# A change to a kernel

A Trainium2 kernel in raw Bass. Each change is traced through the code before it is run; then its result is given, and at the end why.

## The inputs

From the reference program:

~~~python
kernel_name = 'mk_sandwich_d1_jaxref_r4_25b501'
~~~

The reference program's inputs, by name, type and shape:

~~~text
L0_attn_hidden_states: float32 [16, 512, 256]
L0_attn_Wq: float32 [256, 256]
L0_attn_bq: float32 [256]
L0_attn_Wk: float32 [256, 256]
L0_attn_bk: float32 [256]
L0_attn_Wv: float32 [256, 256]
L0_attn_bv: float32 [256]
L0_ffn_ln_gamma: float32 [256]
L0_ffn_ln_beta: float32 [256]
L0_ffn_abel_w: float32 [256, 256]
L0_ffn_abel_b: float32 [256]
L0_ffn_moe_gate_w: float32 [256, 8]
L0_ffn_moe_gate_b: float32 [8]
L0_ffn_ew1: float32 [8, 256, 512]
L0_ffn_eb1: float32 [8, 512]
L0_ffn_ew2: float32 [8, 512, 256]
L0_ffn_eb2: float32 [8, 256]
L0_ffn_gens: float32 [3, 256, 256]
L0_ffn_gc_w: float32 [512, 1]
L0_ffn_gc_b: float32 [1]
~~~

## The kernel

This version passes the check below. Parts that the changes do not touch are left out, as marked.

~~~python
from contextlib import ExitStack
import concourse.bass as bass
from concourse import mybir
F32 = mybir.dt.float32
BF16 = mybir.dt.bfloat16
I32 = mybir.dt.int32
U32 = mybir.dt.uint32
ALU = mybir.AluOpType
ACT = mybir.ActivationFunctionType
AX_X = mybir.AxisListType.X
P = 128
EPS = 1e-5
HEADS, DH, BLK = 16, 16, 64
# ... lines 14 to 36 left out
UNITS = HEADS * NCH
# ... lines 38 to 54 left out
    return q, k, np.eye(P, dtype=np.float32)
NE = 8
# ... lines 57 to 59 left out
NROT = 3
HALVINGS = 6
LEVELS = 4
FIRST_SQUARES = 4
EARLY = 12
LATE_TURN_AT = 3
LATE_AT = [("end", 1), ("end", 2), ("end", 3), ("end", 3),
           ("proj", 0), ("proj", 1), ("proj", 2), ("proj", 3),
           ("quad", 0, 3), ("quad", 0, 3), ("quad", 1, 3), ("quad", 1, 3), ("quad", 1, 3),
# ... lines 69 to 77 stand in the diff
DEST_AT = 6
STATS_AT = 8
SCATTER_AT = (0, 8, 9, 10)
# ... lines 81 to 91 stand in the diff
    before = np.triu(np.ones((P, P), np.float32), 1)
    wide = np.concatenate([np.arange(NE), np.arange(NE) * region, np.arange(tiles)]).astype(np.float32)
# ... lines 94 to 99 left out
def wait(eng, s, value):
    if not isinstance(value, int) or value > 0:
        eng.wait_ge(s, value)
def plain(eng):
    eng.nop(nofuse=True)
class Shape:
    def __init__(self, a):
        self.B, self.S, self.D = a["x"].shape
        self.NTOK = self.S // P
        self.KC = self.D // P
        self.TILES = self.B * self.NTOK
        self.TOKENS = self.TILES * P
        self.F = a["ew1"].shape[2]
        self.FC = self.F // P
        self.REGION, self.RTILES = routed_sizes(self.TOKENS)
        self.RB = RT // P
        self.ZW = self.D + NE + 1
# ... lines 117 to 123 stand in the diff
            return ctx.enter_context(nc.sbuf_tensor(name, shape, dt))
# ... lines 125 to 127 left out
        self.y_rows = rows("y_rows", [z.TOKENS + RT, z.YW])
        self.abel_rows = rows("abel_rows", [z.TOKENS, z.D])
        self.base_rows = rows("base_rows", [z.TOKENS, z.D])
        self.x1_rows = rows("x1_rows", [z.TOKENS, z.D])
        self.eb2_spill = rows("eb2_spill", [NE, z.D])
        at = 2 * P + 2 * NE
# ... lines 134 to 138 left out
        self.affine = sb("affine", [P, 2, z.KC])
        self.mv1 = sb("mv1", [P, z.TILES, 2])
        self.rstd1 = sb("rstd1", [P, z.TILES])
        self.abel_dot = sb("abel_dot", [P, z.TILES])
        self.neg_half = sb("neg_half", [P, z.NTOK])
        self.table = sb("table", [P, 2, z.RTILES], I32)
        self.tail = sb("tail", [P, NE], I32)
    def of_batches(self, rows, z):
        return rows[0:z.TOKENS, :].rearrange("(b p j) d -> b p j d", j=z.NTOK, p=P)
def front(nc, outer, a, z, kept, w1, w2, b1, b2):
    B, S, D, NTOK, KC, FC, RB = z.B, z.S, z.D, z.NTOK, z.KC, z.FC, z.RB
    ZW, YW, AW = z.ZW, z.YW, z.AW
    x = a["x"]
    ctx = ExitStack()
    with ctx:
# ... lines 154 to 157 left out
        def sem(name):
            return outer.enter_context(nc.semaphore(name))
# ... lines 160 to 163 left out
        xin = [sb(f"xin{i}", [P, NTOK, D]) for i in range(2)]
        x1 = sb("x1", [P, NTOK, D])
# ... lines 166 to 169 left out
        xn = sb("xn", [P, NTOK, D])
        xnT = sb("xnT", [P, KC, S])
        split = sb("split", [P, 4, 3, S], BF16)
        resid = sb("resid", [P, 2, S])
# ... lines 174 to 183 left out
        warm = sb("warm", [P, 1])
        mrow = [sb("mrow0", [NT * EARLY, N_MAX, P], BF16), sb("mrow1", [NT * (HEADS - EARLY), N_MAX, P], BF16)]
        pexp = sb("pexp", [P, NPB, S])
        ctxT = sb("ctxT", [P, NG, S])
        rden = sb("rden", [P, 2, HEADS])
        ctxn = sb("ctxn", [P, NTOK, D])
        cstat = sb("cstat", [P, NTOK, 6])
        cmv = sb("cmv", [P, NTOK, 2])
        cveps = sb("cveps", [P, NTOK])
        crstd = sb("crstd", [P, NTOK])
        shift = sb("x_shift", [P, NTOK])
        cshift = sb("ctx_shift", [P, NTOK])
        wab = sb("wab", [P, KC, AW])
        bias_ab = sb("bias_ab", [P, AW])
        before = sb("before", [P, P], BF16)
        ones = sb("ones", [P, P], BF16)
        zb = [sb(f"z{i}", [P, NTOK, ZW]) for i in range(2)]
        pre = [sb(f"pre{i}", [P, NTOK, AW]) for i in range(2)]
        zT = sb("zT", [P, KC, S])
        mask_rows = zT
        st1 = sb("st1", [P, NTOK, 6])
        mv0 = sb("mv0", [P, NTOK, 2])
        ve = sb("ve", [P, 2, NTOK])
        rs = sb("rs", [P, 2, NTOK])
# ... lines 208 to 218 left out
        carry = [sb(f"carry{i}", [P, NE], BF16) for i in range(2)]
# ... lines 220 to 223 left out
        gA = sb("gA", [P, NROT, KC, D])
# ... lines 225 to 231 stand in the diff
            return mem[:, i, :].rearrange("p (k d) -> p k d", d=D)
# ... lines 233 to 240 left out
        eb2_out = late[0:NE, 0:D]
        zero = late[:, 2 * D:2 * D + RB * ZW].rearrange("p (r d) -> p r d", d=ZW)
        tb = late[:, 6 * D:6 * D + 4 * z.RTILES].rearrange("p (n t) -> p n t", n=4)
        cnt = sb("cnt", [P, 5, NE])
# ... lines 245 to 248 left out
        turn = ps("turn", [P, S])
        spill = nc.dram_tensor("split_spill", [2, 4, P, 3, S], BF16, kind="Internal").ap()
# ... lines 251 to 262 left out
        s_xr = sem("s_xr")
        s_bn = sem("s_bn")
# ... lines 265 to 268 left out
        s_xn = sem("s_xn")
        s_xt = sem("s_xt")
        s_xnT = sem("s_xnT")
# ... lines 272 to 275 left out
        s_split = sem("s_split")
        s_spill = [sem(f"s_spill{i}") for i in range(4)]
# ... lines 278 to 280 left out
        s_m2 = [sem(f"s_m2{i}") for i in range(2)]
        s_mrow = [sem(f"s_mrow{i}") for i in range(2)]
        s_sc = sem("s_sc")
# ... lines 284 to 286 left out
        s_turn = sem("s_turn")
        s_rden = sem("s_rden")
        s_ctxn = sem("s_ctxn")
        s_cbn = sem("s_cbn")
        s_cstat = sem("s_cstat")
        s_cveps = sem("s_cveps")
        s_crstd = sem("s_crstd")
        s_cshift = sem("s_cshift")
        s_cln = sem("s_cln")
        s_x1 = sem("s_x1")
        s_x1st = sem("s_x1st")
# ... lines 298 to 301 left out
        g_rs = sem("g_rs")
        g_z = sem("g_z")
# ... lines 304 to 310 left out
        g_carry = sem("g_carry")
# ... lines 312 to 317 left out
        g_df = sem("g_df")
        g_dest = sem("g_dest")
        g_scat = [sem(f"g_scat{i}") for i in range(2)]
        g_abel = sem("g_abel")
        g_abst = sem("g_abst")
        r_scaled = sem("r_scaled")
# ... lines 324 to 341 stand in the diff
        def fill(q, n):
# ... lines 343 to 346 left out
            some = units[(q - B_FROM) * len(units) // span:(q - B_FROM + 1) * len(units) // span]
            third = -(-len(some) // 3)
            return some[(n - 1) * third:n * third]
        def late(*where):
            units = [(h, t) for h in range(EARLY, HEADS) for t in range(NT)]
# ... lines 352 to 358 stand in the diff
                seq.extend(("max", b, h, t) for h, t in units)
# ... lines 360 to 366 left out
            for q in range(QUADS):
# ... lines 368 to 376 left out
                if s == 0 and q == V_QUADS - 1:
                    for what in ("power", 2), ("power", 3), ("cubeT",):
                        seq.extend(what + (i,) for i in range(NROT))
                    for j in reversed(range(LEVELS - 1)):
# ... lines 381 to 398 stand in the diff
        def full(eng, s, *what):
            w, turns = AT[s, what]
            eng.wait_ge(w_full[w], turns + 1)
        def freed(eng, s, *what):
            w, turns = AT[s, what]
            eng.wait_ge(w_free[w], turns + 1)
        def filled(ins, s, *what):
            ins.then_inc(w_full[AT[s, what][0]], 1)
        def emptied(ins, s, *what):
            ins.then_inc(w_free[AT[s, what][0]], 1)
# ... lines 409 to 412 left out
        def load_x(sp, dst, b, done):
            for pos, blk, n in RUNS:
                lo = pos % 2 * BLK
                sp.dma_start(dst[lo:lo + n * BLK, pos // 2, :], x[b, blk * BLK:(blk + n) * BLK, :]).then_inc(done, 16)
        def loads_of(b, par):
            return (b + 2 - par) // 2
        def s_is(s, n):
            return isinstance(s, int) and s == n
        def square_freed(eng, n, kind, i):
            freed(eng, 0 if n < FIRST_SQUARES else B, "square", n, kind, i)
        @block.sync
        def _(sp):
# ... lines 425 to 453 left out
            def restack(b, par, m):
# ... lines 455 to 457 left out
                for g, part in enumerate(parts):
                    src = spill[par, m].rearrange("(h d) s c -> d h s c", d=DH)[:, :, part, :]
                    sp.dma_start(st[par][g:MASK_ROW:NGRP, 8 * half:8 * half + 8, :], src)\
                      .then_inc(s_stack[half], 16)
            def put_maxima(par, b, part):
                sp.wait_ge(s_m2[part], b + 1)
# ... lines 464 to 467 left out
                                 mrow[part][:, n, :]).then_inc(s_mrow[part], 16)
            def store_abel(b, par):
                sp.wait_ge(g_abel, b + 1)
# ... lines 471 to 481 stand in the diff
            def step(s, par, i):
                if here(s, 0):
                    wait(sp, s_sc, (s - 1) * UNITS)
# ... lines 485 to 492 left out
                    if s + 2 < B:
                        sp.wait_ge(s_bn, (s + 1) * NTOK)
                        sp.wait_ge(s_xn, (s + 1) * NTOK)
# ... lines 496 to 546 stand in the diff
                  .then_inc(g_tail, 16)
            sp.wait_ge(g_tail, 16 * (3 + NE))
            sp.wait_ge(g_abst, 32 * B)
            sp.wait_ge(s_x1st, 16 * B)
            sp.wait_ge(g_weights, 16 * (2 + NE))
        @block.tensor
        def _(pe):
            def use(s, *what):
                w, turns = AT[s, what]
                wait(pe, w_free[w], turns)
                return work[w]
            def product(s, what, lhsT, rhs):
# ... lines 559 to 679 left out
                ins.then_inc(s_pv, 1)
# ... lines 681 to 694 stand in the diff
                    pe.wait_ge(g_z, b * NTOK + j + 1)
                    ins = nc.tensor.transpose(out[:, j * P:(j + 1) * P], zb[zp][:, j, k * P:(k + 1) * P],
                                              ident_sb[:, :])
                filled(ins, s, "z", k)
            def dense(s, b, j):
                if j == 0:
                    for k in range(KC):
                        freed(pe, s, "z", k)
                out = use(s, "abel", j)
                for k in range(KC):
                    ins = nc.tensor.matmul(out[:, 0:AW], zT[:, k, j * P:(j + 1) * P], wab[:, k, :],
                                           start=(k == 0), stop=(k == KC - 1))
                filled(ins, s, "abel", j)
            def ranks(s, b, bp):
# ... lines 709 to 715 left out
                for j in range(NTOK - 1):
                    n = NTOK - 1 - j
                    src = chosen[:, j:j + 1, :].broadcast_to([P, n, NE])
# ... lines 719 to 738 stand in the diff
                    if proj:
# ... lines 740 to 748 left out
                for q in range(QUADS):
# ... lines 750 to 773 left out
                    if s_is(s, 0) and q == V_QUADS - 1:
                        series()
# ... lines 776 to 784 stand in the diff
# ... lines 785 to 788 left out
                        elif n == 1:
                            freed(pe, B, "R", 0)
                            turned(B, ("R", 1), prod[:, 0])
# ... lines 792 to 813 stand in the diff
            nc.scalar.activation(warm[:, :], kept.neg_half[:, 0:1], ACT.Exp)
            def evac_xnT(b, k):
                act.wait_ge(s_xt, b * KC + k + 1)
                nc.scalar.copy(xnT[:, k, :], turn[:, :]).then_inc(s_xnT, 1)
            def first_part(b, m):
                full(act, b, "project", m)
                wait(act, s_spill[m], b * 16)
                nc.scalar.activation(split[:, m, 0, :], bank(b, "project", m)[:, :], ACT.Identity,
                                     bias=bqk_sb[:, m:m + 1]).then_inc(s_part1, 1)
# ... lines 823 to 835 left out
            def norm_ctx(b, j):
                if j == 0:
                    act.wait_ge(s_cshift, b + 1)
                nc.scalar.activation(ctxn[:, j, :], ctxn[:, j, :], ACT.Identity, scale=crstd[:, j:j + 1],
                                     bias=cshift[:, j:j + 1]).then_inc(s_cln, 1)
# ... lines 841 to 852 left out
            def abel(b, p):
                act.wait_ge(g_lead, b + 1)
                plain(act)
                nc.scalar.activation(pre[p][:, :, 0:YW], pre[p][:, :, 0:YW], ACT.Gelu).then_inc(g_abel, 1)
            def tanh(b):
                act.wait_ge(g_lead, b + 1)
                wait(act, g_share, b * TOPK)
                nc.scalar.activation(half_tanh[:, :], lead[:, :], ACT.Tanh, scale=0.5).then_inc(g_tanh, 1)
            def copy_rot(s, what, dst):
                full(act, s, *what)
                emptied(nc.scalar.copy(dst, bank(s, *what)[:, :].rearrange("p (k d) -> p k d", d=D)), s, *what)
# ... lines 864 to 867 left out
            def step(s, par, i):
                proj, attend, finish, routes = here(s, 0), here(s, 1), here(s, 2), here(s, 3)
# ... lines 870 to 875 left out
                for q in range(QUADS):
# ... lines 877 to 883 stand in the diff
                    if attend and q == LATE_TURN_AT:
# ... lines 885 to 891 left out
                    if s_is(s, 0) and q == V_QUADS - 1:
                        for r in range(NROT):
                            scaled_power(2, r, square_of[r], 0.25 ** HALVINGS)
                        for r in range(NROT):
# ... lines 896 to 918 stand in the diff
                norm_x(0, 0, j)
            for k in range(KC):
# ... lines 921 to 928 stand in the diff
            for i in range(2):
                nc.vector.memset(vaug[i][:, :, :, DH:32], 0.0).then_inc(s_vpad, 1)
            def stats(b, p):
                for j in range(NTOK):
                    nc.vector.bn_stats(stat[:, j, :], xin[p][:, j, :]).then_inc(s_bn, 1)
                dve.wait_ge(s_bn, (b + 1) * NTOK)
# ... lines 935 to 937 left out
            def negated(b, ready, mean, inv, dst, dst_sem):
                dve.wait_ge(ready, b + 1)
                nc.vector.scalar_tensor_tensor(out=dst[:, :], in0=mean, scalar=-1.0, in1=inv[:, :],
                                               op0=ALU.mult, op1=ALU.mult).then_inc(dst_sem, 1)
# ... lines 942 to 982 left out
            def square(s, n, i):
                what = ("square", n, "product", i)
                full(dve, s, *what)
                emptied(nc.vector.scalar_tensor_tensor(out=gE[:, i], in0=gE[:, i], scalar=2.0, in1=rot(s, *what),
                                                       op0=ALU.mult, op1=ALU.add), s, *what)
# ... lines 988 to 993 left out
            def values(b, par, n):
                full(dve, b, "value", n)
                ins = nc.vector.tensor_tensor(
# ... lines 997 to 1006 left out
            def second_max(b, part):
                dve.wait_ge(s_m1[part], b + 1)
                nc.vector.tensor_tensor(mrow[part][:, 1, :], turn[0:mrow[part].shape[0], 0:P],
                                        mrow[part][:, 0, :], ALU.subtract).then_inc(s_m2[part], 1)
            def evac_z(s, b, k):
                full(dve, s, "z", k)
                if k == 0 and b > 0:
                    for j in range(NTOK):
                        full(dve, s - 1, "abel", j)
# ... lines 1016 to 1031 stand in the diff
                nc.vector.bn_aggr(cmv[:, j, :], cstat[:, j, :]).then_inc(s_cstat, 1)
            def dense(s, b, p, j):
                full(dve, s, "abel", j)
                if j == 0:
                    wait(dve, g_abst, (b - 1) * 32)
                emptied(nc.vector.tensor_tensor(pre[p][:, j, :], bank(s, "abel", j)[:, 0:AW], bias_ab[:, :], ALU.add),
                        s, "abel", j)
            def route(s, b, p):
                for j in range(NTOK):
                    freed(dve, s, "abel", j)
                    plain(dve)
                    nc.vector.max(best[:, j, :], pre[p][:, j, YW:AW]).then_inc(g_best, 1)
                dve.wait_ge(g_best, (b + 1) * NTOK)
                plain(dve)
                for j in range(NTOK):
                    nc.vector.max_index(best_i[:, j, :], best[:, j, :], pre[p][:, j, YW:AW]).then_inc(g_bi, 1)
# ... lines 1048 to 1060 left out
            def count(b, bp):
                dve.wait_ge(g_chosen, b + 1)
                nc.vector.tensor_reduce(batch_sum[:, :], chosen[:, :, :].rearrange("p j e -> p e j"), AX_X, ALU.add)\
                  .then_inc(g_bsum, 1)
                dve.wait_ge(g_bsum, b + 1)
                nc.vector.tensor_tensor(carry[1 - bp][:, :], carry[bp][:, :], batch_sum[:, :], ALU.add)\
                  .then_inc(g_carry, 1)
            def places(s):
                full(dve, s, "rank")
                off = kept.first_row.rearrange("p (o e) -> p o e", o=1).broadcast_to([P, NTOK, NE])
                ranked = bank(s, "rank")[:, 0:NTOK * NE].rearrange("p (j e) -> p j e", e=NE)
                emptied(nc.vector.tensor_tensor(place[:, :, :], ranked, off, ALU.add), s, "rank")
# ... lines 1073 to 1110 left out
            def step(s, par, i):
# ... lines 1112 to 1143 left out
                for q in range(QUADS):
# ... lines 1145 to 1159 left out
                    if routes:
                        for j in ABEL_AT.get(q, ()):
                            dense(s, s - 3, 1 - par, j)
# ... lines 1163 to 1174 stand in the diff
                                d = dst[:, k, k * P:(k + 1) * P]
                                ins = nc.vector.tensor_tensor(d, d, kept.ident, ALU.add)
                            ins.then_inc(r_plus, 1)
                    if routes and q == RANK_AT:
# ... lines 1179 to 1186 stand in the diff
                    dve.wait_ge(g_load, N_LOAD * 16)
# ... lines 1188 to 1197 stand in the diff
                ins.then_inc(g_t, 1)
                dve.wait_ge(g_t, chain[0])
# ... lines 1200 to 1208 stand in the diff
                                         ALU.arith_shift_right))
# ... lines 1210 to 1214 left out
            no, total = kept.tile_no, upto_f[:, NE - 1:NE]
# ... lines 1216 to 1233 left out
        def _(pool):
            pool.wait_ge(s_half, 1)
            def inverse(n, ready, per, var, mid, mid_sem, dst, dst_sem):
                pool.wait_ge(ready, per * n + per)
                plain(pool)
                nc.gpsimd.tensor_scalar(mid[:, :], var, EPS, None, ALU.add).then_inc(mid_sem, 1)
                pool.wait_ge(mid_sem, n + 1)
                nc.gpsimd.tensor_tensor(dst[:, :], mid[:, :], kept.neg_half[:, :], ALU.pow).then_inc(dst_sem, 1)
# ... lines 1242 to 1247 left out
            def residual(b):
                pool.wait_ge(s_xr, (b + 1) * LOADS)
                plain(pool)
                for j in range(NTOK):
                    pool.wait_ge(s_cln, b * NTOK + j + 1)
                    nc.gpsimd.tensor_tensor(x1[:, j, :], x1[:, j, :], ctxn[:, j, :], ALU.add).then_inc(s_x1, 1)
            def scatter(s, b, bp):
                pool.wait_ge(g_zw, b + 1)
                pool.wait_ge(g_zi, b + 1)
# ... lines 1257 to 1277 stand in the diff
            def step(s, par, i):
# ... lines 1279 to 1285 left out
                if here(s, 2):
# ... lines 1287 to 1300 stand in the diff
    B, D, NTOK, KC, F, FC, RB = z.B, z.D, z.NTOK, z.KC, z.F, z.FC, z.RB
    ZW, YW, RTILES = z.ZW, z.YW, z.RTILES
    largest = NE * z.REGION
    exp_ctx = ExitStack()
    with exp_ctx:
        def sb(name, shape, dt=F32):
            return exp_ctx.enter_context(nc.sbuf_tensor(name, shape, dt))
        def sem(name):
            return outer.enter_context(nc.semaphore(name))
# ... lines 1310 to 1553 left out
    B, D, NTOK, YW = z.B, z.D, z.NTOK, z.YW
# ... lines 1555 to 1558 left out
        def sem(name):
            return outer.enter_context(nc.semaphore(name))
        NB = 4
        def some(name, shape, dt=F32):
# ... lines 1563 to 1659 left out
            def normed(b):
                n = b % NB
                act.wait_ge(f_nm, b + 1)
                wait(act, f_out[n], (b // NB) * len(RUNS) * 16)
                plain(act)
                for j in range(NTOK):
                    nc.scalar.activation(o[n][:, j, :], u[n][:, j, :], ACT.Identity, scale=frs[n][:, j:j + 1],
                                         bias=fnm[n][:, j:j + 1]).then_inc(f_o, 1)
# ... lines 1668 to 1674 left out
            def inverse(b):
                n = b % NB
                pool.wait_ge(f_ve, b + 1)
                nc.gpsimd.tensor_tensor(frs[n][:, :], fve[n][:, :], kept.neg_half[:, :], ALU.pow).then_inc(f_rs, 1)
# ... lines 1679 to 1691 left out
        kept = Kept(nc, outer, z)
# ... lines 1693 to 1695 left out
        w2 = weight("w2", [P, NE, z.FC, z.D])
# ... lines 1697 to 1706 left out
    at = {k[len("L0_attn_"):]: np.asarray(v) for k, v in inputs.items() if k.startswith("L0_attn_")}
    ff = {k[len("L0_ffn_"):]: np.asarray(v) for k, v in inputs.items() if k.startswith("L0_ffn_")}
    x = at["hidden_states"]
    B, S, D = x.shape
# ... lines 1711 to 1740 left out
~~~

## The check

Each version is built for the chip and then run in the instruction-level simulator with its race detector on. The run must end, and the outputs must be finite and agree with the reference within bounds. A version can fail by a data race, a semaphore race, a deadlock, NaN or inf, wrong values, a read of memory that it has not written, or a refusal by the build. The simulator fills memory that was never written with NaN and refuses most reads of bytes that still belong to an earlier tile.

## Change 1, to the kernel above

~~~diff
--- before.py
+++ after.py
@@ -69,9 +69,14 @@
            ("quad", 2, 1), ("quad", 2, 2), ("quad", 2, 3)]
 V_QUADS = 2
 ABEL_AT = {1: (0, 1), 2: (2, 3)}
-SQUARE_AT = {3: (0, "turned"), 4: (0, "product"), 5: (1, "turned"), 6: (1, "product"),
-             7: (2, "turned"), 8: (2, "product"), 9: (3, "turned"), 10: (3, "product")}
-LAST_SQUARE_AT = {0: (4, "turned"), 1: (4, "product"), 2: (5, "turned"), 3: (5, "product"), 5: (6, "turned")}
+NROTS = range(3)
+SQUARE_AT = {3 + n: [(n // 2, "product" if n % 2 else "turned", i) for i in NROTS] for n in range(2 * FIRST_SQUARES)}
+LAST_SQUARE_AT = {0: [(4, "turned", 0), (4, "turned", 1), (4, "turned", 2)],
+                  1: [(4, "product", 0)], 2: [(4, "product", 1)],
+                  3: [(4, "product", 2), (5, "turned", 0), (5, "turned", 1)],
+                  4: [(5, "turned", 2), (5, "product", 0)], 5: [(5, "product", 1)],
+                  6: [(5, "product", 2), (6, "turned", 0)]}
+LAST_NORM_CTX, LAST_STATS_AT, LAST_Z_AT = 3, 6, 10
 TANH_AT = 4
 RANK_AT = 5
 NORM_CTX, NORM_X = 5, 6
@@ -81,11 +86,10 @@
 TURN_XN = [8, 10]
 PLUS_AT = 7
 R_AT = (8, 9, 10)
-W2_AT = range(8)
 def routed_sizes(tokens):
     region = tokens + RT
     tiles = (TOPK * tokens + NE * (RT - 1)) // RT
-    return region, tiles + -tiles % 4
+    return region, tiles
 def ffn_constants(tokens):
     import numpy as np
     region, tiles = routed_sizes(tokens)
@@ -117,7 +121,7 @@
         self.YW = self.D + 1
         self.AW = self.D + 1 + NE
         assert self.D == HEADS * DH and self.S == 8 * BLK and self.NTOK == TB
-        assert self.RTILES == 4 * self.B + 8 and self.FC == 4
+        assert self.RTILES == 4 * self.B + 7 and self.FC == 4
 class Kept:
     def __init__(self, nc, ctx, z):
         def sb(name, shape, dt=F32):
@@ -225,7 +229,12 @@
         gE = sb("gE", [P, NROT, KC, D])
         gET = sb("gET", [P, NROT, KC, D])
         gAT, prod = gET, gA
-        w2T = [xnT[:, :, :], xn[:, :, :].rearrange("p j d -> p (j d)").rearrange("p (k f) -> p k f", k=KC)]
+        def as_w2(flat):
+            return flat.rearrange("p (k f) -> p k f", k=KC)
+        parts_mem = split[:, :, :, :].rearrange("p m c s -> p (m c s)").bitcast(F32)
+        w2T = [xnT[:, :, :], as_w2(xn[:, :, :].rearrange("p j d -> p (j d)")), resid[:, :, :]]
+        w2T += [as_w2(xin[i][:, :, :].rearrange("p j d -> p (j d)")) for i in range(2)]
+        w2T += [as_w2(parts_mem[:, i * KC * z.F:(i + 1) * KC * z.F]) for i in range(3)]
         eb2T = sb("eb2T", [P, KC, NE])
         late = pexp[:, :, :].rearrange("p n s -> p (n s)")
         def matrix(mem, i):
@@ -324,18 +333,18 @@
         r_term = sem("r_term")
         r_sum = sem("r_sum")
         r_plus = sem("r_plus")
-        r_w2 = [sem(f"r_w2{i}") for i in range(2)]
-        r_eb = sem("r_eb")
+        r_w2 = [sem(f"r_w2{i}") for i in range(NE)]
         g_tail = sem("g_tail")
         g_zero = sem("g_zero")
         g_table = sem("g_table")
+        g_tailrow = sem("g_tailrow")
         g_t = sem("g_t")
         N_CONST, N_LOAD, N_INIT = 3, 6, 7
         LOADS = len(RUNS) * 16
         SCATTERS = NTOK * TOPK * 16
         block = ctx.enter_context(nc.Block())
         def steps(eng, step):
-            for s in range(B + 3):
+            for s in range(B + 1):
                 step(s, s % 2, s // 2)
         def here(s, lag):
             return not isinstance(s, int) or 0 <= s - lag < B
@@ -352,7 +361,7 @@
             return [unit for unit, at in zip(units, LATE_AT) if at == where]
         def squares(s, q):
             at = SQUARE_AT if s == 0 else LAST_SQUARE_AT if s == B else {}
-            return at.get(q)
+            return at.get(q, [])
         def order_of(s):
             seq = []
             def maxima(b, units):
@@ -381,18 +390,28 @@
                         seq.extend(("horner", j, i) for i in range(NROT))
                 if here(s, 3):
                     seq.extend(("abel", j) for j in ABEL_AT.get(q, ()))
-                seq.extend(("square",) + squares(s, q) + (i,) for i in range(NROT) if squares(s, q))
+                seq.extend(("square",) + one for one in squares(s, q))
                 if here(s, 3) and q == RANK_AT:
                     seq.append(("rank",))
                 if s == B and q in R_AT:
                     seq.append(("R", R_AT.index(q)))
-                if s > B and q in W2_AT and q % 2 == s % 2:
-                    seq.extend(("w2", q // 2, half) for half in range(FC // 2))
-            if s == B + 2:
-                seq.extend([("eb2",), ("total",)])
+                if s == B and q == LAST_Z_AT:
+                    seq.extend(("late z", k) for k in range(KC))
             return seq
+        def order_behind():
+            first, second = B + 1, B + 2
+            def w2_parts(*some):
+                return [(first, ("w2", e, half)) for e in some for half in range(FC // 2)]
+            return [(first, ("ctx", j)) for j in range(NTOK)] \
+                + [(first, ("abel", j)) for j in range(NTOK)] \
+                + [(first, ("eb2",))] + w2_parts(0) + [(first, ("rank",))] + w2_parts(1) \
+                + [(second, ("z", k)) for k in range(KC)] + [(second, ("abel", j)) for j in range(NTOK)] \
+                + w2_parts(2)[:1] + [(second, ("rank",)), (second, ("total",))] \
+                + w2_parts(2)[1:] + w2_parts(*range(3, NE))
         AT = {}
-        for s_, what_ in [(s_, what_) for s_ in range(B + 3) for what_ in order_of(s_)]:
+        for s_, what_ in [(s_, what_) for s_ in range(B + 1) for what_ in order_of(s_)] + order_behind():
+            if what_[0] == "late z":
+                s_, what_ = B + 1, ("z",) + what_[1:]
             AT[s_, what_] = len(AT) % 4, len(AT) // 4
         def bank(s, *what):
             return work[AT[s, what][0]]
@@ -471,11 +490,26 @@
                 plain(sp)
                 sp.dma_start(kept.of_batches(kept.abel_rows, z)[b], pre[par][:, :, 0:D]).then_inc(g_abst, 16)
                 sp.dma_start(kept.of_batches(kept.y_rows, z)[b], pre[par][:, :, 0:YW]).then_inc(g_abst, 16)
-            def load_w2(e):
-                sp.dma_start(w2T[e % 2], a["ew2T"][e].rearrange("(k p) f -> p k f", p=P)).then_inc(r_w2[e % 2], 16)
-            def load_w2_behind(e):
-                full(sp, B + 1 + (e - 2) // 4, "w2", (e - 2) % 4, 1)
-                load_w2(e)
+            def load_w2():
+                for n in range(V_QUADS):
+                    full(sp, B - 1, "value", n)
+                for m in range(4):
+                    sp.wait_ge(s_spill[m], B * 16)
+                sp.wait_ge(s_split, B * 4)
+                sp.wait_ge(s_bn, B * NTOK)
+                sp.wait_ge(s_xn, B * NTOK)
+                for e in range(NE):
+                    sp.dma_start(w2T[e], a["ew2T"][e].rearrange("(k p) f -> p k f", p=P)).then_inc(r_w2[e], 16)
+            def load_x1(b):
+                wait(sp, g_z, b * NTOK)
+                plain(sp)
+                wait(sp, s_x1st, b * 16)
+                plain(sp)
+                load_x(sp, x1, b, s_xr)
+            def store_x1(b):
+                sp.wait_ge(s_x1, (b + 1) * NTOK)
+                plain(sp)
+                sp.dma_start(kept.of_batches(kept.x1_rows, z)[b], x1[:, :, :]).then_inc(s_x1st, 16)
             def load_w1(some):
                 for e in some:
                     sp.dma_start(w1[:, e, :, :], a["ew1"][e].rearrange("(k p) f -> p k f", p=P)).then_inc(g_weights, 16)
@@ -496,51 +530,34 @@
                         plain(sp)
                         load_x(sp, xin[par], s + 2, s_xin[par])
                 if here(s, 2):
-                    b = s - 2
-                    wait(sp, g_z, b * NTOK)
-                    plain(sp)
-                    wait(sp, s_x1st, b * 16)
-                    plain(sp)
-                    load_x(sp, x1, b, s_xr)
+                    load_x1(s - 2)
+                if s == B:
+                    load_w2()
                 if here(s, 4):
                     store_abel(s - 4, par)
-                if s_is(s, B + 1):
-                    load_w2_behind(2)
-                    load_w2_behind(3)
                 if here(s, 1):
                     put_maxima(1 - par, s - 1, 1)
                 if here(s, 2):
-                    b = s - 2
-                    sp.wait_ge(s_x1, (b + 1) * NTOK)
-                    plain(sp)
-                    sp.dma_start(kept.of_batches(kept.x1_rows, z)[b], x1[:, :, :]).then_inc(s_x1st, 16)
+                    store_x1(s - 2)
                 if here(s, 0):
                     put_maxima(par, s, 0)
-                if s_is(s, B):
-                    for n in range(V_QUADS):
-                        full(sp, B - 1, "value", n)
-                    for e in range(2):
-                        load_w2(e)
-                if s_is(s, B + 1):
-                    sp.wait_ge(s_sc, B * UNITS)
-                    load_w1(range(NE // 2))
-                    load_w2_behind(4)
-                    load_w2_behind(5)
-                if s_is(s, B + 2):
-                    load_w2_behind(6)
-                    load_w2_behind(7)
-                    load_w1(range(NE // 2, NE))
             steps(sp, step)
-            store_abel(B - 1, (B - 1) % 2)
-            sp.wait_ge(r_eb, 1)
+            load_x1(B - 1)
+            sp.wait_ge(s_sc, B * UNITS)
+            load_w1(range(NE))
+            store_abel(B - 3, (B - 3) % 2)
+            freed(sp, B + 1, "eb2")
             sp.dma_start(kept.eb2_spill, eb2_out).then_inc(g_tail, 16)
             sp.wait_ge(g_tail, 16)
             sp.dma_start(b2[:, :, :], kept.eb2_spill.rearrange("(o e) d -> o e d", o=1).broadcast_to([P, NE, D]))\
               .then_inc(g_tail, 16)
+            store_x1(B - 1)
+            store_abel(B - 2, (B - 2) % 2)
             sp.wait_ge(g_zero, 2)
             pad = NE * z.REGION
             sp.dma_start(kept.z_rows[pad:pad + RT, :].rearrange("(r p) d -> p r d", p=P), zero).then_inc(g_tail, 16)
-            sp.wait_ge(g_table, 1)
+            store_abel(B - 1, (B - 1) % 2)
+            sp.wait_ge(g_tailrow, 1)
             for e in range(NE):
                 row = sp.value_load(kept.tail[0:1, e:e + 1], min_val=e * z.REGION, max_val=e * z.REGION + z.TOKENS)
                 sp.dma_start(kept.z_rows[bass.ds(row, RT), :].rearrange("(r p) d -> p r d", p=P), zero)\
@@ -681,14 +698,22 @@
             def turn_ctx(b, j):
                 if j == 0:
                     pe.wait_ge(s_ctxT, (b + 1) * NG)
-                    pe.wait_ge(s_xnT, min(b + 3, B) * KC)
-                    pe.wait_ge(s_m2[0], min(b + 2, B))
-                    pe.wait_ge(s_m2[1], b + 1)
-                wait(pe, s_ctxn, b * NTOK + j)
+                if b == B - 1:
+                    out = use(B + 1, "ctx", j)
+                else:
+                    out = turn
+                    if j == 0:
+                        pe.wait_ge(s_xnT, min(b + 3, B) * KC)
+                        pe.wait_ge(s_m2[0], min(b + 2, B))
+                        pe.wait_ge(s_m2[1], b + 1)
+                    wait(pe, s_ctxn, b * NTOK + j)
                 for g in range(NG):
-                    ins = nc.tensor.transpose(turn[:, g * P:(g + 1) * P], ctxT[:, g, j * P:(j + 1) * P],
+                    ins = nc.tensor.transpose(out[:, g * P:(g + 1) * P], ctxT[:, g, j * P:(j + 1) * P],
                                               ident_sb[:, :])
-                ins.then_inc(s_turn, 1)
+                if b == B - 1:
+                    filled(ins, B + 1, "ctx", j)
+                else:
+                    ins.then_inc(s_turn, 1)
             def turn_z(s, b, zp, k):
                 out = use(s, "z", k)
                 for j in range(NTOK):
@@ -719,20 +744,27 @@
                     ins = nc.tensor.matmul(out[:, (j + 1) * NE:NTOK * NE], ones[:, :], src,
                                            start=False, stop=(n == 1))
                 filled(ins, s, "rank")
-            def experts_out(s, q):
-                n = q // 2
-                e = 4 * (s - B - 1) + n
-                pe.wait_ge(r_w2[e % 2], 16 * (e // 2 + 1))
-                if e == 0:
-                    freed(pe, B, "R", 2)
-                for half in range(FC // 2):
-                    out = use(s, "w2", n, half)
-                    for f in range(2):
-                        c = (half * 2 + f) * P
-                        for k in range(KC):
-                            ins = nc.tensor.matmul(out[:, f * D:(f + 1) * D], w2T[e % 2][:, k, c:c + P],
-                                                   prod[:, 2, k, :], start=(k == 0), stop=(k == KC - 1))
-                    filled(ins, s, "w2", n, half)
+            def experts_out(e, half):
+                pe.wait_ge(r_w2[e], 16)
+                out = use(B + 1, "w2", e, half)
+                for f in range(2):
+                    c = (half * 2 + f) * P
+                    for k in range(KC):
+                        ins = nc.tensor.matmul(out[:, f * D:(f + 1) * D], w2T[e][:, k, c:c + P],
+                                               prod[:, 2, k, :], start=(k == 0), stop=(k == KC - 1))
+                filled(ins, B + 1, "w2", e, half)
+            def biases_out():
+                freed(pe, B, "R", 2)
+                out = use(B + 1, "eb2")
+                for k in range(KC):
+                    ins = nc.tensor.matmul(out[0:NE, 0:D], eb2T[:, k, :], prod[:, 2, k, :],
+                                           start=(k == 0), stop=(k == KC - 1))
+                filled(ins, B + 1, "eb2")
+            def total():
+                pe.wait_ge(g_carry, B)
+                out = use(B + 2, "total")
+                filled(nc.tensor.matmul(out[:, 0:NE], ones[:, :], carry[B % 2][:, :], start=True, stop=True),
+                       B + 2, "total")
             def step(s, par, i):
                 proj, attend, finish, routes = here(s, 0), here(s, 1), here(s, 2), here(s, 3)
                 for m in range(4):
@@ -776,9 +808,8 @@
                     if routes:
                         for j in ABEL_AT.get(q, ()):
                             dense(s, s - 3, j)
-                    if squares(s, q):
-                        for r in range(NROT):
-                            square(s, *squares(s, q), r)
+                    for one in squares(s, q):
+                        square(s, *one)
                     if routes and q == RANK_AT:
                         ranks(s, s - 3, 1 - par)
                     if s_is(s, B) and q in R_AT:
@@ -792,22 +823,36 @@
                         else:
                             freed(pe, B, "R", 1)
                             product(B, ("R", 2), prod[:, 1], gE[:, 2])
-                    if isinstance(s, int) and s > B and q in W2_AT and q % 2 == s % 2:
-                        experts_out(s, q)
+                    if s == B and q == LAST_Z_AT:
+                        for k in range(KC):
+                            turn_z(B + 1, B - 2, (B - 2) % 2, k)
                 if attend:
                     pv_quad(s - 1, 1 - par, QUADS - 1)
             pe.wait_ge(s_ident, 16)
             for k in range(KC):
                 turn_xn(0, k)
             steps(pe, step)
-            out = use(B + 2, "eb2")
+            for j in range(NTOK):
+                turn_ctx(B - 1, j)
+            for j in range(NTOK):
+                dense(B + 1, B - 2, j)
+            biases_out()
+            experts_out(0, 0)
+            experts_out(0, 1)
+            ranks(B + 1, B - 2, (B - 2) % 2)
+            experts_out(1, 0)
+            experts_out(1, 1)
             for k in range(KC):
-                ins = nc.tensor.matmul(out[0:NE, 0:D], eb2T[:, k, :], prod[:, 2, k, :],
-                                       start=(k == 0), stop=(k == KC - 1))
-            filled(ins, B + 2, "eb2")
-            pe.wait_ge(g_carry, B)
-            out = use(B + 2, "total")
-            filled(nc.tensor.matmul(out[:, 0:NE], ones[:, :], carry[B % 2][:, :], start=True, stop=True), B + 2, "total")
+                turn_z(B + 2, B - 1, (B - 1) % 2, k)
+            for j in range(NTOK):
+                dense(B + 2, B - 1, j)
+            experts_out(2, 0)
+            ranks(B + 2, B - 1, (B - 1) % 2)
+            total()
+            experts_out(2, 1)
+            for e in range(3, NE):
+                for half in range(FC // 2):
+                    experts_out(e, half)
         @block.scalar
         def _(act):
             act.wait_ge(s_half, 1)
@@ -877,7 +922,7 @@
                     for n in range(GROUP):
                         if attend:
                             exps(s - 1, q, n)
-                        if q == NORM_CTX and finish:
+                        if q == (LAST_NORM_CTX if s == B else NORM_CTX) and finish:
                             norm_ctx(s - 2, n)
                         if q == NORM_X and (not isinstance(s, int) or s + 1 < B):
                             norm_x(s + 1, 1 - par, n)
@@ -896,23 +941,17 @@
                             scaled_power(3, r, cube_of[r], 0.5 ** HALVINGS)
                         for r in range(NROT):
                             copy_rot(0, ("cubeT", r), gET[:, r])
-                    if squares(s, q) and squares(s, q)[1] == "turned":
-                        for r in range(NROT):
-                            copy_rot(s, ("square",) + squares(s, q) + (r,), gET[:, r])
+                    for one in squares(s, q):
+                        if one[1] == "turned":
+                            copy_rot(s, ("square",) + one, gET[:, one[2]])
                     if s_is(s, B) and q in R_AT:
                         n = R_AT.index(q)
                         copy_rot(B, ("R", n), prod[:, n])
-                    if isinstance(s, int) and s > B and q in W2_AT and q % 2 == s % 2:
-                        n = q // 2
-                        for half in range(FC // 2):
-                            copy_rot(s, ("w2", n, half),
-                                     w2[:, 4 * (s - B - 1) + n, 2 * half:2 * half + 2, :])
                 if proj:
                     first_max(s, 0)
-                if routes:
+                if routes and s < B:
                     abel(s - 3, 1 - par)
-                    if attend and s < B:
-                        nc.scalar.activation(warm[:, :], kept.neg_half[:, 0:1], ACT.Exp)
+                    nc.scalar.activation(warm[:, :], kept.neg_half[:, 0:1], ACT.Exp)
                 if attend:
                     evac_ctx(s - 1, NG - 1)
             for j in range(NTOK):
@@ -921,8 +960,31 @@
                 evac_xnT(0, k)
             act.wait_ge(s_const, N_CONST * 16)
             steps(act, step)
-            full(act, B + 2, "eb2")
-            nc.scalar.copy(eb2_out, bank(B + 2, "eb2")[0:NE, 0:D]).then_inc(r_eb, 1)
+            def copy_w2(e, half):
+                copy_rot(B + 1, ("w2", e, half), w2[:, e, 2 * half:2 * half + 2, :])
+            abel(B - 3, (B - 3) % 2)
+            for j in range(NTOK):
+                norm_ctx(B - 1, j)
+            full(act, B + 1, "eb2")
+            emptied(nc.scalar.copy(eb2_out, bank(B + 1, "eb2")[0:NE, 0:D]), B + 1, "eb2")
+            copy_w2(0, 0)
+            copy_w2(0, 1)
+            tanh(B - 2)
+            abel(B - 2, (B - 2) % 2)
+            copy_w2(1, 0)
+            copy_w2(1, 1)
+            full(act, B + 2, "z", 1)
+            for j in range(NTOK):
+                full(act, B + 1, "abel", j)
+            emptied(nc.scalar.activation(zT[:, 1, :], bank(B + 2, "z", 1)[:, :], ACT.Identity,
+                                         scale=kept.affine[:, 0, 1:2], bias=kept.affine[:, 1, 1:2]), B + 2, "z", 1)
+            tanh(B - 1)
+            abel(B - 1, (B - 1) % 2)
+            copy_w2(2, 0)
+            copy_w2(2, 1)
+            for e in range(3, NE):
+                for half in range(FC // 2):
+                    copy_w2(e, half)
         @block.vector
         def _(dve):
             nc.vector.memset(kept.neg_half[:, :], -0.5).then_inc(s_half, 1)
@@ -1016,16 +1078,26 @@
                 emptied(nc.vector.tensor_scalar(zT[:, k, :], bank(s, "z", k)[:, :], kept.affine[:, 0, k:k + 1],
                                                 kept.affine[:, 1, k:k + 1], ALU.mult, ALU.add), s, "z", k)
             def finish_a(b, j):
-                dve.wait_ge(s_turn, b * NTOK + j + 1)
-                tv = turn[:, :].rearrange("p (h e) -> p h e", e=32)
+                if b == B - 1:
+                    full(dve, B + 1, "ctx", j)
+                    src = bank(B + 1, "ctx", j)
+                else:
+                    dve.wait_ge(s_turn, b * NTOK + j + 1)
+                    src = turn
+                tv = src[:, :].rearrange("p (h e) -> p h e", e=32)
                 nc.vector.reciprocal(rden[:, j % 2, :], tv[:, :, DH]).then_inc(s_rden, 1)
                 dve.wait_ge(s_rden, b * NTOK + j + 1)
                 if j == 0:
                     wait(dve, s_x1, b * NTOK)
                 inv = rden[:, j % 2, :].rearrange("p (h o) -> p h o", o=1).broadcast_to([P, HEADS, DH])
-                nc.vector.tensor_tensor(ctxn[:, j, :].rearrange("p (h d) -> p h d", d=DH),
-                                        tv[:, :, 0:DH], inv, ALU.mult).then_inc(s_ctxn, 1)
-                dve.wait_ge(s_ctxn, b * NTOK + j + 1)
+                ins = nc.vector.tensor_tensor(ctxn[:, j, :].rearrange("p (h d) -> p h d", d=DH),
+                                              tv[:, :, 0:DH], inv, ALU.mult)
+                if b == B - 1:
+                    emptied(ins, B + 1, "ctx", j)
+                    freed(dve, B + 1, "ctx", j)
+                else:
+                    ins.then_inc(s_ctxn, 1)
+                    dve.wait_ge(s_ctxn, b * NTOK + j + 1)
                 nc.vector.bn_stats(cstat[:, j, :], ctxn[:, j, :]).then_inc(s_cbn, 1)
                 dve.wait_ge(s_cbn, b * NTOK + j + 1)
                 plain(dve)
@@ -1163,12 +1235,11 @@
                     if routes and q == max(ABEL_AT):
                         route(s, s - 3, 1 - par)
                         count(s - 3, 1 - par)
-                    if squares(s, q) and squares(s, q)[1] == "product":
-                        for r in range(NROT):
-                            square(s, squares(s, q)[0], r)
+                    for n, kind, r in squares(s, q):
+                        if kind == "product":
+                            square(s, n, r)
                     if s_is(s, B) and q == PLUS_AT:
-                        for r in range(NROT):
-                            square_freed(dve, HALVINGS, "turned", r)
+                        square_freed(dve, HALVINGS, "turned", 0)
                         plain(dve)
                         for dst in (gE[:, 0], gE[:, 1], gE[:, 2], gET[:, 0]):
                             for k in range(KC):
@@ -1179,8 +1250,11 @@
                         places(s)
                     if routes and q == DEST_AT:
                         destinations(s, s - 3, 1 - par)
-                    if finish and q == STATS_AT:
+                    if finish and q == (LAST_STATS_AT if s == B else STATS_AT):
                         second_stats(s - 2)
+                    if s == B and q == LAST_Z_AT:
+                        for k in range(KC):
+                            evac_z(B + 1, B - 2, k)
                 if proj:
                     second_max(s, 0)
                 if s_is(s, 0):
@@ -1188,10 +1262,43 @@
                     nc.vector.tensor_copy(before[:, :], kept.cst[:, P:2 * P]).then_inc(g_init, 1)
                     dve.wait_ge(g_init, N_INIT)
             steps(dve, step)
+            def residual_behind(b):
+                dve.wait_ge(s_xr, (b + 1) * LOADS)
+                plain(dve)
+                for j in range(NTOK):
+                    dve.wait_ge(s_cln, b * NTOK + j + 1)
+                    nc.vector.tensor_tensor(x1[:, j, :], x1[:, j, :], ctxn[:, j, :], ALU.add).then_inc(s_x1, 1)
+            def normed_behind(b, bp):
+                dve.wait_ge(g_rs, b + 1)
+                dve.wait_ge(g_scat[bp], (b // 2) * SCATTERS)
+                plain(dve)
+                for j in range(NTOK):
+                    nc.vector.tensor_scalar(zb[bp][:, j, 0:D], x1[:, j, :], mv0[:, j, 0:1], rs[:, 1, j:j + 1],
+                                            ALU.subtract, ALU.mult).then_inc(g_z, 1)
+            first, second = (B + 1, B - 2, (B - 2) % 2), (B + 2, B - 1, (B - 1) % 2)
+            for j in range(NTOK):
+                finish_a(B - 1, j)
+            for j in range(NTOK):
+                dense(*first, j)
+            negated(B - 1, s_crstd, cmv[:, :, 0], crstd, cshift, s_cshift)
+            route(*first)
+            count(*first[1:])
+            residual_behind(B - 1)
+            second_stats(B - 1)
+            places(B + 1)
+            destinations(*first)
+            normed_behind(*second[1:])
+            evac_z(B + 2, B - 1, 0)
             dve.wait_ge(s_pv, B * QUADS)
             plain(dve)
             nc.vector.memset(zero[:, :, 0:ZW - 1], 0.0).then_inc(g_zero, 1)
             nc.vector.tensor_copy(zero[:, :, ZW - 1], kept.pad_row).then_inc(g_zero, 1)
+            for j in range(NTOK):
+                dense(*second, j)
+            route(*second)
+            count(*second[1:])
+            places(B + 2)
+            destinations(*second)
             chain = [0]
             def link(ins):
                 chain[0] += 1
@@ -1200,9 +1307,10 @@
                 return chain[0]
             full(dve, B + 2, "total")
             count_f, tiles_f, upto_f = cnt[:, 0, :], cnt[:, 1, :], cnt[:, 2, :]
-            link(nc.vector.tensor_copy(count_f, bank(B + 2, "total")[:, 0:NE]))
+            emptied(nc.vector.tensor_copy(count_f, bank(B + 2, "total")[:, 0:NE]), B + 2, "total")
+            freed(dve, B + 2, "total")
             link(nc.vector.tensor_tensor(cnt[:, 3, :], count_f, kept.first_row, ALU.add))
-            link(nc.vector.tensor_copy(kept.tail[:, :], cnt[:, 3, :]))
+            nc.vector.tensor_copy(kept.tail[:, :], cnt[:, 3, :]).then_inc(g_tailrow, 1)
             link(nc.vector.tensor_scalar(cnt[:, 4, :], count_f, float(RT - 1), None, ALU.add))
             link(nc.vector.tensor_copy(cnt_i[:, 0, :], cnt[:, 4, :]))
             link(nc.vector.tensor_scalar(cnt_i[:, 1, :], cnt_i[:, 0, :], RT.bit_length() - 1, None,
@@ -1257,21 +1365,24 @@
                 pool.wait_ge(g_dest, b + 1)
                 plain(pool)
                 for j in range(NTOK):
-                    if j > 0 and (not isinstance(s, int) or s <= B):
+                    if j > 0 and s < B:
                         pool.wait_ge(s_pv, (s - 1) * QUADS + SCATTER_AT[j])
                         plain(pool)
                     for k in range(TOPK):
                         idx = to_row[bp][:, j, k:k + 1]
                         pool.indirect_dma_start(kept.z_rows, bass.IndirectOffsetOnAxis(ap=idx, axis=0),
                                                 zb[bp][:, j, :], None).then_inc(g_scat[bp], 16)
-            def normed(b, bp, earlier):
+            def scales(b):
                 pool.wait_ge(g_ve, (b + 1) * 2)
                 nc.gpsimd.tensor_tensor(rs[:, :, :], ve[:, :, :], neg_halves[:, :, :], ALU.pow).then_inc(g_rs, 1)
                 pool.wait_ge(g_rs, b + 1)
                 pool.wait_ge(g_mv1, b + 1)
+                plain(pool)
+                nc.gpsimd.tensor_copy(kept.rstd1[:, bass.ds(b * NTOK, NTOK)], rs[:, 0, :])
+            def normed(b, bp, earlier):
+                scales(b)
                 wait(pool, g_scat[bp], earlier * SCATTERS)
                 plain(pool)
-                nc.gpsimd.tensor_copy(kept.rstd1[:, bass.ds(b * NTOK, NTOK)], rs[:, 0, :])
                 for j in range(NTOK):
                     nc.gpsimd.tensor_scalar(zb[bp][:, j, 0:D], x1[:, j, :], mv0[:, j, 0:1], rs[:, 1, j:j + 1],
                                             ALU.subtract, ALU.mult).then_inc(g_z, 1)
@@ -1287,14 +1398,18 @@
                     b = s - 2
                     inverse(b, s_cstat, NTOK, cmv[:, :, 1], cveps, s_cveps, crstd, s_crstd)
                     residual(b)
-                if isinstance(s, int) and s > B and here(s, 2):
+                if s == B:
                     normed(s - 2, par, i - 1)
                 if here(s, 3):
                     scatter(s, s - 3, 1 - par)
-                if here(s, 2) and (not isinstance(s, int) or s <= B):
+                if here(s, 2) and s < B:
                     normed(s - 2, par, i - 1)
             ln1(0)
             steps(pool, step)
+            inverse(B - 1, s_cstat, NTOK, cmv[:, :, 1], cveps, s_cveps, crstd, s_crstd)
+            scales(B - 1)
+            scatter(B + 1, B - 2, (B - 2) % 2)
+            scatter(B + 2, B - 1, (B - 1) % 2)
             for i in range(2):
                 pool.wait_ge(g_scat[i], (B // 2) * SCATTERS)
 def experts(nc, outer, a, z, kept, w1, w2, b1, b2, xs):
~~~

### Trace

1. The hunks in diff order.
- Schedule tables: squares become lists of (n, kind, i). Step B gets its own norm, stats and z slots.
- `routed_sizes` loses the padding to 4, and `RTILES` becomes 4B+7.
- `w2T`: two buffers become eight, over `xnT`, `xn`, `resid`, `xin[0..1]` and three parts of `split`.
- Semaphores: eight `r_w2`, `g_tailrow` added, `r_eb` gone. `steps` now ends at s = B.
- `order_of` / `order_behind` / `AT`: turns of the four `work` banks.
- SP: `load_w2`, `load_x1`, `store_x1` and a tail.
- PE: `turn_ctx` of the last batch goes to a work bank; `experts_out`, `biases_out`, `total` and a tail follow.
- ACT: tail with w2 copies and half of the last `zT`.
- DVE: `finish_a`, plus-identity, `residual_behind`, `normed_behind`, tail, `g_tailrow`.
- Pool: `scales` split out, `normed` before `scatter` at s = B, tail.

2. Sizes. `split` is 4·3·512 bf16 = 12288 bytes per partition, which is 3072 fp32. One w2 is KC·F = 2·512 = 1024 fp32, so three fit exactly. `xn` and each `xin` hold 4·256 = 1024, `xnT` and `resid` 2·512 = 1024. All eight fit, and no buffer grows. Semaphores grow by six (r_w2 +6, g_tailrow +1, r_eb −1); the total cannot be formed.

3. Are the eight buffers dead when SP loads them at step B? `xnT` is read by the value products, and `full(sp, B - 1, "value", n)` waits for both; the products needed every evacuated `xnT`, hence every transpose of `xn`. `xin` is read by `bn_stats` and by the ACT normalisation: `s_bn` B·NTOK and `s_xn` B·NTOK cover both. `split` is read by spill DMAs: `s_spill[m]` B·16. `resid` is scratch of the splitting, whose lines are left out; `s_split` B·4 is the count of four parts per batch. x loads into `xin` stop at `s + 2 < B`, and each landed before its `bn_stats`. PE waits `r_w2[e]` 16, one DMA per semaphore. Closed by those waits.

4. Bank order. The PE tail issues ctx ×4, abel ×4, eb2, w2(0) ×2, rank, w2(1) ×2, z ×2, abel ×4, w2(2,0), rank, total, w2(2,1), then the rest. `order_behind` lists the same sequence. In step B the late z comes after R at q = 10 in both, stored under `(B + 1, ("z", k))`, the key that `turn_z(B + 1, ...)` uses.

5. Does the tail deadlock? Entry n needs entry n−4 freed.
- ACT reaches `norm_ctx(B-1)` after `abel(B-3)`. It needs `s_cshift`, which DVE gives after `finish_a`, `dense(first)` and Pool's `inverse(B-1)`. None needs ACT's tail copies: the eight ctx and abel entries are freed by DVE.
- w2(1,0) waits for eb2, freed by ACT after `norm_ctx`. z1 waits for the first rank, freed by `places(B + 1)`.
- DVE's `residual_behind` needs `s_xr`: SP's `load_x1(B-1)` needs `g_z` (B−1)·NTOK, given by Pool's `normed(B-2)` in step B, and `s_x1st` (B−1)·16 from `store_x1(B-2)`.
- The second abel0 waits for w2(1,0), copied after `tanh(B-2)` and `abel(B-2)`; both follow `route(first)`. abel2 waits for z0 (DVE), abel3 for z1 (ACT).
- w2(3,0) waits for w2(2,0), copied after `abel(B-1)`, which needs `route(second)`, ahead of any wait for total.
- `dense(second)` waits `g_abst` (B−2)·32, that is `store_abel(B-3)`, which SP issues before waiting on eb2.
No cycle in the printed lines.

6. Two engines now increment `g_z` and `s_x1`: Pool for early batches, DVE for B−1. Can increments mix? DVE's first `s_x1` follows `s_xr` B·LOADS, which follows SP's wait for `g_z` (B−1)·NTOK and `s_x1st` (B−1)·16; the latter followed all earlier `s_x1`. So Pool's increments are all in. The same chain orders the new x1 load, and `mv0` overwritten by `second_stats(B-1)`, after Pool's `normed(B-2)` reads.

7. `zb` at `normed_behind`: b = B−1 waits `g_scat[bp]` (b//2)·SCATTERS. Earlier batches of that parity number (B−1)//2 = b//2, so every earlier scatter from that buffer has landed. It also waits `g_rs` B, given by `scales(B - 1)`, which Pool runs before its tail scatters.

8. `carry` and `chosen`: `count(second)` writes `carry[B%2]`, which `ranks(first)` reads, since (B−2)%2 = B%2. `places(B + 1)` waited for that rank first. `total` reads `carry[B%2]` after `g_carry` B.

9. `zT` for B+2 is written by DVE (k = 0) and ACT (k = 1). Both wait for all four abel banks of B+1 to be full, so the dense products have read `zT`. PE waits for both to be freed. ACT's `scale*x+bias` is the same affine. Late z in step B waits for step B's abel banks through `evac_z`'s `s - 1`, and those keys exist.

10. Squares. Step B runs n = 4 and n = 5 for all three i, then only `(6, "turned", 0)`. Is a transpose lost? Plus-identity uses `gE[0..2]` and `gET[:, 0]` only; the operands of R 0 are left out, but R 1 and R 2 use `prod` and `gE`. The removed waits on turned 1 and 2 had also proved the last updates of `gE[1]` and `gE[2]`. Now `gE[2]` is updated on DVE at q = 6 and read by DVE at q = 7, and `square_freed(dve, HALVINGS, "turned", 0)` does not depend on that update. The Trainium skill's Vector page warns that a DVE read after write without a semaphore can be stale.

11. What lies between? At q = 6, after the squares, DVE runs `destinations` and `second_stats(B-2)`. The latter feeds Pool through `g_ve` and has dependent statistics (bn_stats, then bn_aggr); its internal waits are left out. The skill describes VectorE as strict FIFO, and one intervening DVE operation removes the measured stale read. A wait on a later DVE result also places the `gE[2]` write before it. The hazard is thus covered, with some doubt over how strictly the detector reads it.

12. pexp aliases: ACT writes `eb2_out` once eb2 is full, and PE issued that after the last pv; the skill says matmuls complete in program order. `zero` is written after `s_pv`. `load_w1` waits `s_sc`; what shares `w1` is left out.

13. Tail table: `cnt[:, 3]` is linked before the copy to `kept.tail`; SP reads it after `g_tailrow`. `total` is freed before `count_f` is read. `g_tail` still sums to 3 + NE DMAs. RTILES: 8·255/256 truncates to 7, so 4B+7 agrees with the assert; the tile loop is left out.

14. `finish_a` for B−1: `emptied` then `freed` replaces `s_ctxn`, whose remaining waits count earlier batches only. ACT's norm of step B at q = 3 depends on where DVE's `negated` stands, which is left out.

15. Weighing. No printed line gives a certain fault. The riskiest new access is DVE's plus-identity on `gE[:, 2]`, closed by the DVE work at q = 6 that follows the update; next are the w2 loads into dead buffers, closed by `load_w2`'s waits. The odd tile count and the early norm rest on unseen lines. The forecast is a pass.

Verdict before the run: it passes the check (chance of passing: 77 in 100).

### Result

The version failed with a semaphore race.

~~~text
SemaphoreRace: DVE (I-17542) waits for semaphore $188 g_abst >= 448, which can be met by SP (I-1168) (incremented it to 432), SP (I-1169) (incremented it to 448) and also by SP (I-1179) (incremented it to 464), SP (I-1180) (incremented it to 480): on hardware the wait may pass after either.
~~~

## Trying a fix

DVE I-17542 is the wait of `dense(*second, 0)`: `(b - 1) * 32` with b = B-1 is 448, so B = 16. It counts the stores of batches 0 to 13. SP I-1168 and I-1169 are `store_abel(B - 3)`; I-1179 and I-1180 are `store_abel(B - 2)`. The change's SP tail issues the latter behind `g_abel` only. That shows ACT finished batch 14, neither that DVE passed its batch 15 wait nor that batch 13's stores landed; the one `g_tail` wait between is on the small eb2 spill, and one queue does not order completions. A repair must put each store pair after the previous pair's increments. A `g_abst` wait of `b * 32` inside `store_abel` does so at every call, including `store_abel(B - 3)` against the 416 wait.

~~~diff
--- before.py
+++ after.py
@@ -487,4 +487,5 @@
                                  mrow[part][:, n, :]).then_inc(s_mrow[part], 16)
             def store_abel(b, par):
+                wait(sp, g_abst, b * 32)
                 sp.wait_ge(g_abel, b + 1)
                 plain(sp)
~~~

Batch 14's stores are now issued only after `g_abst` reached 448, so their increments follow the counted ones. The new wait names only stores already issued by SP, whose completion needs no later instruction, so it adds no deadlock; its own count is safe because later stores follow it. No memory or semaphore is added. The remaining risk is a second fault in the long tail or in the step B schedule that this error hid. Chance of passing: 72 in 100.

The patched version passed the check.

The passing run bears out the cure: each pair now follows the previous pair's increments. It does not show that the 416 wait could race; the patched version was not run on a chip. "behind `g_abel` only" is false: SP's waits for the eb2 bank, `g_tail` and `s_x1` also precede. "A repair must put each store pair after the previous pair's increments" is too strict: the fault reported needs only batch 14's pair ordered, and ordering it after DVE's wait, or one semaphore for each buffer parity, would serve too. Given up is overlap between successive pairs, unneeded before batch 15's, which only SP's final wait follows.

## Why change 1 failed

The DMA page of the Trainium skill states the rule: DMAs in flight sharing a semaphore can meet a wait through the later one's early engine increments. On the chip the stored rows can be wrong: DVE may overwrite `pre[1]` while batch 13 is still being stored (not run). Before the change, `load_w2_behind(4)` in step B+1 waited, through PE's product, for the load of expert 2's weights, which SP had issued after batch 13's stores. Each engine's increment lands after that engine's earlier writes, so this likely kept the two pairs apart.

The trace in hindsight. Step 5 quoted the decisive wait, "`dense(second)` waits `g_abst` (B−2)·32, that is `store_abel(B-3)`", but tested it only for deadlock: that the store is issued earlier. It took the count to stand for those stores. Step 6 asked whether increments mix for `g_z` and `s_x1`, but never for `g_abst`.

Step 15's "No printed line gives a certain fault" is therefore false: the printed SP tail and DVE's order give the reported race, and the access it ranked riskiest was not the one that failed.

The shared semaphore and the same wait also stood in the passing kernel. Earlier pairs are likely ordered by `load_x1`, in the changed version too: it waits for an x1 store that SP issued after the previous abel pair. The new tail has no such wait between `store_abel(B - 3)` and `store_abel(B - 2)`.

Steps 10 and 11 leave a doubt about `gE[:, 2]`; the patched version leaves those lines unchanged, and it passed, which settles nothing for a chip.

To carry over. When a change moves DMA stores into a new tail, check for each intermediate wait on their shared semaphore whether the next buffer's store can be issued before that wait passes. If so, and if its increments are not ordered after the counted ones either, the count does not identify which store landed. Order the next store after the wait or after the counted increments, or give each buffer parity its own semaphore.
